# A change to a kernel

A Trainium2 kernel in raw Bass. Each change is traced through the code before it is run; then its result is given, and at the end why.

## The inputs

From the reference program:

~~~python
kernel_name = 'mk_adaln_ffn_d1_seqx_r4_1af548'
~~~

The reference program's inputs, by name, type and shape:

~~~text
x: float32 [64, 64, 256]
cond_1024: float32 [64, 256]
L0_cond_gate_w: float32 [768, 4]
L0_cond_gate_b: float32 [4]
L0_cond_time_w: float32 [256, 8]
L0_cond_time_b: float32 [8]
L0_cond_ew1: float32 [4, 256, 1024]
L0_cond_eb1: float32 [4, 1024]
L0_cond_ew2: float32 [4, 1024, 256]
L0_cond_eb2: float32 [4, 256]
L0_cond_sw1: float32 [256, 1024]
L0_cond_sb1: float32 [1024]
L0_cond_sw2: float32 [1024, 256]
L0_cond_sb2: float32 [256]
L0_ffn_index_b: int32 [512]
L0_ffn_index_t: int32 [512]
L0_ffn_sw1: float32 [128, 256]
L0_ffn_sb1: float32 [128]
L0_ffn_sw2: float32 [128, 256]
L0_ffn_sb2: float32 [128]
L0_ffn_sw3: float32 [256, 128]
L0_ffn_sb3: float32 [256]
L0_ffn_s_ln_g: float32 [128]
L0_ffn_s_ln_b: float32 [128]
L0_ffn_sg_w: float32 [1, 256]
L0_ffn_sg_b: float32 [1]
L0_ffn_eg_w: float32 [8, 256]
L0_ffn_eg_b: float32 [8]
L0_ffn_exp_bias: float32 [8]
L0_ffn_ew1: float32 [8, 128, 256]
L0_ffn_eb1: float32 [8, 128]
L0_ffn_ew2: float32 [8, 128, 256]
L0_ffn_eb2: float32 [8, 128]
L0_ffn_ew3: float32 [8, 256, 128]
L0_ffn_eb3: float32 [8, 256]
L0_ffn_sel_ln_g: float32 [128]
L0_ffn_sel_ln_b: float32 [128]
~~~

## The kernel

This version passes the check below. Parts that the changes do not touch are left out, as marked.

~~~python
from contextlib import ExitStack, contextmanager
import concourse.bass as bass
from concourse import mybir
F32 = mybir.dt.float32
F16 = mybir.dt.float16
I32 = mybir.dt.int32
ACT = mybir.ActivationFunctionType
ALU = mybir.AluOpType
AX = mybir.AxisListType
P = 128
NB, NT, D = 64, 64, 256
TOK = NB * NT
H = 1024
E, SH = 4, 4
DB, HB = D // P, H // P
HEAD = NT // 3
HP = HEAD + (NT - 2 * HEAD)
WS = 1024.0
# ... lines 19 to 31 left out
NSLOT = -(-(NR * SLOTS + sum(LEAD)) // 4) * 4
# ... lines 33 to 36 left out
XC = TOK + SEG + 2
WE = 8192
FE, FH, M = 8, 128, 512
MG = M // P
EPS = 1e-5
ROUND = 12582912.0
NJ = FE + 1
# ... lines 44 to 49 left out
FC = 512
NQ = TOK // FC
NH = 2 * NQ
# ... lines 53 to 56 left out
def program(nc, a):
    with ExitStack() as ctx:
        def sb(name, shape, dt=F32):
            return ctx.enter_context(nc.sbuf_tensor(name, shape, dt))
        def sem(name):
            return ctx.enter_context(nc.semaphore(name))
        W = sb("W", [P, (E + 1) * WE], F16)
        X = sb("X", [P, 2 * DB, XC], F16)
        acc = sb("acc", [P, DB, COLS])
        hbuf = sb("hbuf", [P, 2, 2, HB, CH], F16)
        h32 = sb("h32", [P, 4, 2 * CH])
        xs = sb("xs", [P, 2, 2 * DB, CH], F16)
        ytmp = sb("ytmp", [P, 2, DB, CH])
        ident = sb("ident", [P, P])
        onesm = sb("onesm", [P, P])
        tri = sb("tri", [P, P])
        stage = sb("stage", [P, 2, 1024])
        F0 = sb("F0", [P, 1024], F16)
        V0 = sb("V0", [P, 2, D], F16)
        w3e = sb("w3e", [P, FE, D])
# ... lines 77 to 79 left out
        vals = sb("vals", [P, MG, 4], F16)
# ... lines 81 to 86 left out
        fb1 = sb("fb1", [P, NJ])
        fb2 = sb("fb2", [P, NJ])
        gam = sb("gam", [P, 2])
# ... lines 90 to 98 left out
        xtok = X[:, :, 1:1 + TOK].rearrange("p k (b t) -> p k b t", t=NT)
# ... lines 100 to 110 left out
        oh16 = prep[:, MX:MX + MG * MX // 2].bitcast(F16).rearrange("p (g s) -> p g s", g=MG)
# ... lines 112 to 122 left out
        w30, vg, ce8w = f0w[:, 0:D], f0w[:, D:2 * D], f0w[0:FE, D:2 * D]
        late = [acc[:, 1, q * CB * BS:(q + 1) * CB * BS] for q in range(12, 15)]
        b3e, betrep, mean0, b3s = late[0][0:FE, 0:D], late[1][:, 0:P], late[1][:, P:2 * P], late[2][:, 0:D]
# ... lines 126 to 129 left out
        betm = xsw[:, 4 * NSLOT:4 * NSLOT + 2 * FE * FE].bitcast(F32).rearrange("p (e f) -> p e f", f=FE)
        yw = ytmp[:, :, :, :].rearrange("p a b c -> p (a b c)")
        lhs = yw[:, 0:260].bitcast(F16).rearrange("p (u k c) -> p u k c", u=2, k=2)
# ... lines 133 to 136 left out
        ps1 = [ctx.enter_context(nc.psum_tensor(f"ps_hidden{j}", [P, 512], F32)) for j in range(4)]
        psy2 = ctx.enter_context(nc.psum_tensor("ps_out", [P, 2, 512], F32))
        psy = [psy2[:, j, :] for j in range(2)]
        psg = ctx.enter_context(nc.psum_tensor("ps_small", [P, 512], F32))
        pst = ctx.enter_context(nc.psum_tensor("ps_turn", [P, 512], F32))
        zeros = hbuf[:, 0, 0, 0:2, :].rearrange("p h c -> p (h c)")
        def w1(e, part, db, hb):
            return W[:, bass.ds(e * WE + (part * 2048 + db * 1024 + hb * P), P)]
        def w2(e, part, hb, db):
            return W[:, bass.ds(e * WE + (4096 + part * 2048 + hb * D + db * P), P)]
        def fw(part, which, db):
            at = (part * 2 + which) * 2 * P + db * P
# ... lines 149 to 246 left out
        SW = W32[:, 0:E * WE // 2]
        def take(base, lo, shape, dt=F32):
            n = 1
            for s in shape:
                n *= s
            words = n if dt is not F16 else n // 2
            v = base[:, lo:lo + words]
            if dt is not F32:
                v = v.bitcast(dt)
            names = "abc"[:len(shape)]
            if len(shape) == 1:
                return v
            return v.rearrange(f"p ({' '.join(names)}) -> p {' '.join(names)}",
                               **{c: s for c, s in zip(names, shape)})
        GC = NJ * P
        CR, GR = 3, 6
        chl = take(SW, 0, [CR, 2 * DB, FC], F16)
        ghl = take(SW, 3072, [GR, 2, FC], F16)
        s32 = take(SW, 6144, [2, FC])
        g32 = take(SW, 7168, [2, FC])
        sq = take(SW, 8192, [2, FC])
# ... lines 268 to 273 stand in the diff
        gcg32 = take(hw, 2 * GC, [GC])
        sqg = h32[:, :, :].rearrange("p a b -> p (a b)")[:, 0:GC]
        xw = X[:, :, :].bitcast(F32)
        moe, moe2, xg = yw[:, 0:D], yw[:, D:2 * D], yw[:, 2 * D:3 * D]
        ce8 = yw[0:FE, 3 * D:4 * D]
        stf = stage[:, :, :].rearrange("p a b -> p (a b)")
        ctab = stf[0:1, 0:MX].bitcast(I32)
        rwr = take(stf, 640, [DB, 9])
        rb = stf[:, 668:677]
        eb = stf[:, 680:688]
        io8 = stf[:, 690:698]
        fb2s = stf[:, 700:701]
        rlg = stf[:, 712:721]
        rsg = stf[:, 724:733]
        rsel = stf[:, 736:744]
        rcand = stf[:, 748:756]
        roh = stf[:, 760:768]
        rm = stf[:, 772:782]
        rse = stf[:, 790:798]
        rstdg = stf[:, 800:800 + NJ]
        tmg = stf[:, 812:812 + NJ]
        rstd = stf[:, 836:836 + NQ * MG]
        tms = stf[:, 868:868 + 2 * MG]
        qms = stf[:, 876:876 + 2 * MG]
        sums2 = stf[:, 884:884 + NQ * MG]
# ... lines 299 to 304 stand in the diff
        misc_in, w3s_in, ce8_in, xg_in = sem("misc_in"), sem("w3s_in"), sem("ce8_in"), sem("xg_in")
        x_rows_in = [sem(f"x_rows_in{q}") for q in range(NQ)]
        const2_ready = sem("const2_ready")
        c_hi, c_lo = sem("c_hi"), sem("c_lo")
        s_ready, g_made, g_hi, g_ready = sem("s_ready"), sem("g_made"), sem("g_hi"), sem("g_ready")
        c_done, sq_ready = sem("c_done"), sem("sq_ready")
# ... lines 311 to 316 stand in the diff
        score_ready, diff_ready, mix_ready = sem("score_ready"), sem("diff_ready"), sem("mix_ready")
        hot2_ready, hot_turned, hot_taken, pick_mm = (sem("hot2_ready"), sem("hot_turned"), sem("hot_taken"),
                                                      sem("pick_mm"))
# ... lines 320 to 326 stand in the diff
        def product(which, j):
            n = (j + 1) // 2
            c = (j - SETS[n][0] + which * 2) * P
            return ps1[2 + n % 2][:, c:c + P]
        def centre_bank(n):
            return (ps1[3][:, :], ps1[2][:, :], psy[0][:, 0:P])[n]
        def last_bank(j):
            bank = (ps1[3][:, :], ps1[2][:, :], psy[0], pst[:, :], psg[:, :])[j // 2]
            return bank[:, j % 2 * D:(j % 2 + 1) * D]
        def row_bank(k, n):
            pair = (ps1[0], ps1[1]) if k in (5, 7) else (pst, psg)
            return pair[n // 2][:, n % 2 * D:(n % 2 + 1) * D]
        def fwg(j, which, db):
# ... lines 340 to 343 left out
        def halves(k, part):
            return chl[:, k % CR, part * DB:(part + 1) * DB, :].rearrange("p d (b t) -> p d b t", t=NT)
# ... lines 346 to 354 left out
        def stage2_loads(sp):
            def rows_in(j):
                s = (NPIECE + j) % 2
                if j < 2:
                    sp.wait_ge(r_split, NPIECE - 1 + j)
                else:
                    sp.wait_ge(xc_out[s], 16 * (j // 2))
                sp.dma_start(stage[:, s, :].rearrange("p (n d) -> p n d", d=D),
                             a["xR"][j * FC:(j + 1) * FC, :].rearrange("(n p) d -> p n d", p=P)) \
                    .then_inc(xc_in[s], 16)
            def rows_out(j):
                s = (NPIECE + j) % 2
                sp.wait_ge(xc_made, j + 1)
                sp.dma_start(a["xc"][j], stage[:, s, :]).then_inc(xc_out[s], 16)
            rows_in(0)
            for j in range(1, NQ):
                rows_in(j)
                rows_out(j - 1)
            rows_out(NQ - 1)
            for s in range(2):
                sp.wait_ge(xc_out[s], 16 * (NQ // 2))
            sp.wait_ge(key_ready, 1)
            sp.dma_start(a["keys"].rearrange("(g p) -> p g", p=P), f4[:, 8, :],
                         allow_slow_non_contiguous=True).then_inc(key_out, 16)
            sp.wait_ge(key_out, 16)
            sp.dma_start(keyrow, a["keys"].partition_broadcast(P)).then_inc(key_in, 16)
            sp.wait_ge(rows_ready, 1)
            sp.dma_start(a["gcols"].rearrange("(g p) -> p g", p=P), gcol,
                         allow_slow_non_contiguous=True).then_inc(gcol_out, 16)
            sp.wait_ge(gcol_out, 16)
            sp.dma_start(ctab, a["gcols"].unsqueeze(0)).then_inc(misc_in, 16)
            for dst, src in ((rwr, a["rw"]), (rb, a["rb"].partition_broadcast(P)),
                             (eb, a["eb"].partition_broadcast(P))):
                sp.dma_start(dst, src).then_inc(misc_in, 16)
            sp.wait_ge(ce8_out, 16)
            sp.wait_ge(summed_all, 1)
            for k in range(NQ):
                if k == NQ - 1:
                    sp.wait_ge(late_done, 2)
                sp.dma_start(xw[:, :, k * D:(k + 1) * D],
                             a["xc"][k].rearrange("p (n d) -> p n d", d=D)).then_inc(x_rows_in[k], 16)
                if k == 1:
                    sp.dma_start(fwr, a["fw"]).then_inc(fwr_in, 16)
                    sp.dma_start(w3s, a["w3t"][:, 0:D]).then_inc(w3s_in, 16)
                    sp.dma_start(ce8, a["ce8"]).then_inc(ce8_in, 16)
            out = a["out"].rearrange("(k n p) d -> p k n d", p=P, n=MG)
            for k in range(NQ):
                for h in range(2):
# ... lines 403 to 408 stand in the diff
                if k == NQ - 1:
                    act.wait_ge(late_done, 2)
                if k >= CR:
                    act.wait_ge(ab_done[1], k - CR + 1)
                nc.scalar.activation(halves(k, 0), summed(k), ACT.Copy).then_inc(c_hi, 1)
            def silu(k):
                act.wait_ge(ab_done[0], k + 1)
                if k >= 2:
                    act.wait_ge(g_made, k - 1)
                nc.scalar.activation(s32[:, k % 2, :], ps1[0][:, :], ACT.Silu,
                                     bias=fb1[:, 0:1], scale=1.0 / WS).then_inc(s_ready, 1)
            def square(k):
                act.wait_ge(c_done, k + 1)
                for n in range(MG):
                    i = nc.scalar.activation(sq[:, k % 2, n * P:(n + 1) * P], psy[k % 2][:, n * P:(n + 1) * P],
                                             ACT.Square, accum_out=sums2[:, k * MG + n:k * MG + n + 1])
                i.then_inc(sq_ready, 1)
            def g_high(k):
# ... lines 427 to 429 left out
                nc.scalar.activation(ghl[:, k % GR, 0, :], g32[:, k % 2, :], ACT.Copy,
                                     scale=1.0 / WS).then_inc(g_hi, 1)
            def gsilu(g, n):
                act.wait_ge(gab_done, g * 5 + (n + 1))
                for j in range(SETS[n][0], SETS[n][0] + SETS[n][1]):
                    i = nc.scalar.activation(sg[:, j * P:(j + 1) * P], product(0, j), ACT.Silu,
                                             bias=fb1[:, j:j + 1])
                i.then_inc(gs_ready, 1)
            def score(g):
                act.wait_ge(logit_ready, g + 1)
                nc.scalar.activation(rsg, rlg, ACT.Sigmoid).then_inc(score_ready, 1)
            def mix(g):
                act.wait_ge(diff_ready, g + 1)
# ... lines 443 to 452 stand in the diff
                act.wait_ge(sq_ready, 2 * q + 6)
                two = slice((2 * q + 4) * MG, (2 * q + 6) * MG)
                nc.scalar.activation(roots2[:, two], sums2[:, two], ACT.Sqrt, bias=epss,
                                     scale=WS * WS / FH).then_inc(root_made, 1)
            def groot(g):
                act.wait_ge(gvar_taken, g + 1)
                nc.scalar.activation(tmg, tmg, ACT.Sqrt).then_inc(groot_made, 1)
            act.wait_ge(misc_in, 4 * 16)
            cols = [act.alloc_register(f"act_column{j}") for j in range(16)]
            act.wait_ge(summed_all, 1)
            c_high(0)
            c_high(1)
            for at in range(P - ACOLS, P, 16):
                act.load(cols, ctab[0:1, at:at + 16])
                for j, x in enumerate(cols):
                    col = act.snap(x, min_val=0, max_val=COLS - 1)
                    i = nc.scalar.activation(cgT[:, :, at + j:at + j + 1], column(col), ACT.Copy)
            i.then_inc(cg_act, 1)
            for k in range(NQ):
                silu(k)
                if k + 2 < NQ:
# ... lines 474 to 483 left out
                    gsilu(0, 3)
                if k == 7:
                    mix(0)
                    gsilu(0, 4)
            root(0)
            square(NQ - 1)
            gcentre(0, 0)
            gcentre(0, 1)
            root(1)
            gcentre(0, 2)
            groot(0)
            def group(g):
                for n in range(5):
# ... lines 497 to 502 stand in the diff
            groups_of(act, group)
        def stage2_pe(pe, output_late):
            pe.wait_ge(const2_ready, 1)
            def first(k):
                pe.wait_ge(c_hi, k + 1)
                for which in range(2):
                    if k >= 1:
                        pe.wait_ge((s_ready, g_made)[which], k)
                    n = 0
                    for xp, wp in ((0, 0), (0, 1), (1, 0)):
                        if which == 0 and xp == 1:
                            pe.wait_ge(c_lo, k + 1)
                        for db in range(DB):
                            mm = pe.matmul(ps1[which][:, :], fw(wp, which, db), chl[:, k % CR, 2 * xp + db, :],
                                           start=(n == 0), stop=(n == 5))
                            n += 1
                    mm.then_inc(ab_done[which], 1)
            def centre(k):
# ... lines 521 to 525 left out
                for n in range(MG):
                    for part in range(2):
                        mm = pe.matmul(psy[k % 2][:, n * P:(n + 1) * P], ghl[:, k % GR, part, n * P:(n + 1) * P], Cm,
                                       start=(part == 0), stop=(part == 1))
                mm.then_inc(c_done, 1)
            def second(k):
                if k >= 6:
                    pe.wait_ge(row_done, 2 * (k - 1))
                elif k == 5:
                    pe.wait_ge(g_made, NQ)
                elif k >= 1:
                    pe.wait_ge(row_done, 2 * k)
                for n in range(MG):
                    for i, (gp, vp) in enumerate(((0, 0), (0, 1), (1, 0))):
                        mm = pe.matmul(row_bank(k, n), ghl[:, k % GR, gp, n * P:(n + 1) * P], V0[:, vp, :],
                                       start=(i == 0), stop=(i == 2))
                mm.then_inc(u_done, 1)
            def router(g):
                pe.wait_ge(cg_pool, g + 1)
                pe.wait_ge(cg_act, 1)
                for db in range(DB):
                    pe.matmul(ps1[2][:, P:P + 9], cgT[:, db, :], rwr[:, db, :],
                              start=(db == 0), stop=(db == DB - 1))
            def gfirst(g, s):
                if s >= 2:
                    pe.wait_ge(gg_made, g * 5 + (s - 1))
                for j in range(SETS[s][0], SETS[s][0] + SETS[s][1]):
                    for which in range(2):
                        for db in range(DB):
                            mm = pe.matmul(product(which, j), fwg(j, which, db), cgT[:, db, :],
                                           start=(db == 0), stop=(db == DB - 1))
                mm.then_inc(gab_done, 1)
            def turn_hot(g):
                pe.wait_ge(hot2_ready, g + 1)
                pe.wait_ge(gg_made, g * 5 + 4)
                pe.transpose(ps1[3][0:FE, 0:P], roh, ident[:, :]).then_inc(hot_turned, 1)
            def gcentre(g, n):
                pe.wait_ge(gg_made, g * 5 + (4, 5, 5)[n])
                if n == 0:
                    pe.wait_ge(hot_taken, g + 1)
                if n == 2:
                    pe.wait_ge(sq_ready, NQ)
                j0, m = PARTS[n]
                pe.matmul(centre_bank(n), Cm32, gg[:, j0 * P:(j0 + m) * P], start=True,
                          stop=True).then_inc(gcen_done, 1)
            def gvariance(g):
                pe.wait_ge(gsq_ready, g * 3 + 3)
                for j in range(NJ):
                    mm = pe.matmul(psy[0][:, D + j:D + j + 1], sqg[:, j * P:(j + 1) * P], onesm[:, 0:1],
                                   start=True, stop=True)
                mm.then_inc(gvar_mm, 1)
# ... lines 577 to 594 stand in the diff
                first(k)
                if k == 6:
                    pe.wait_ge(fwr_in, 16)
                    router(0)
                    gfirst(0, 0)
                    gfirst(0, 1)
                centre(k - 1)
                if k >= 4:
                    second(k - 4)
                if k == 6:
# ... lines 605 to 612 stand in the diff
            for n in range(3):
                gcentre(0, n)
            pe.wait_ge(w3s_in, 16)
            pe.wait_ge(ce8_in, 16)
            pick(0)
            second(6)
            second(7)
            gvariance(0)
            gsecond(0)
            def group(g):
                pe.wait_ge(moe_ready, g)
                router(g)
                for s in range(5):
                    gfirst(g, s)
                turn_hot(g)
# ... lines 628 to 631 left out
                gsecond(g)
            groups_of(pe, group)
        def stage2_dve(dve, link, late_store):
            def c_low(k):
                dve.wait_ge(c_hi, k + 1)
                if k == NQ - 1:
                    dve.wait_ge(late_done, 2)
                nc.vector.tensor_tensor(halves(k, 1), summed(k), halves(k, 0), ALU.subtract).then_inc(c_lo, 1)
            def gated(k):
# ... lines 641 to 644 left out
                nc.vector.scalar_tensor_tensor(g32[:, k % 2, :], ps1[1][:, :], fb2s[:, 0:1], s32[:, k % 2, :],
# ... lines 646 to 654 left out
            def rows(k):
# ... lines 656 to 659 left out
                for n in range(MG):
# ... lines 661 to 663 left out
                    if n % 2 == 1:
                        i.then_inc(row_done, 1)
# ... lines 666 to 670 left out
            def glinks(g):
                def glink(i):
                    count[0] += 1
                    i.then_inc(gstep, 1)
                    dve.wait_ge(gstep, g * total[0] + count[0])
                return glink
            def logits(g):
                dve.wait_ge(gs_ready, g * 5 + 1)
                nc.vector.tensor_tensor(rlg, ps1[2][:, P:P + 9], rb, ALU.add).then_inc(logit_ready, 1)
# ... lines 680 to 685 left out
                                                       sg[:, j * P:(j + 1) * P], ALU.add, ALU.mult)
                i.then_inc(gg_made, 1)
            def choose(g):
                glink = glinks(g)
                dve.wait_ge(score_ready, g + 1)
                glink(nc.vector.tensor_tensor(rsel, rsg[:, 1:9], eb, ALU.add))
                glink(nc.vector.tensor_reduce(rm[:, 0:1], rsel, AX.X, ALU.max))
                glink(nc.vector.scalar_tensor_tensor(rcand, rsel, rm[:, 0:1], io8, ALU.is_equal, ALU.mult))
                glink(nc.vector.tensor_reduce(rm[:, 1:2], rcand, AX.X, ALU.min))
                nc.vector.tensor_scalar(roh, io8, rm[:, 1:2], None, ALU.is_equal).then_inc(hot2_ready, 1)
                dve.wait_ge(hot2_ready, g + 1)
                glink(nc.vector.tensor_tensor(rcand, roh, rsg[:, 1:9], ALU.mult))
                glink(nc.vector.tensor_reduce(rm[:, 5:6], rcand, AX.X, ALU.add))
# ... lines 699 to 705 stand in the diff
                glink(nc.vector.tensor_scalar(rm[:, 3:4], rm[:, 6:7], 0.5, 0.5, ALU.mult, ALU.add))
                glink(nc.vector.tensor_scalar(rm[:, 4:5], rm[:, 6:7], -0.5, 0.5, ALU.mult, ALU.add))
                dve.wait_ge(xg_in, g * 16 + 16)
                glink(nc.vector.scalar_tensor_tensor(moe, c0b, rm[:, 3:4], xg, ALU.mult, ALU.add))
                glink(nc.vector.tensor_scalar(rse, roh, rm[:, 4:5], None, ALU.mult))
            def groots_in(g):
                dve.wait_ge(gvar_mm, g + 1)
                nc.vector.tensor_scalar(tmg, psy[0][:, D:D + NJ], 1.0 / FH, EPS, ALU.mult,
                                        ALU.add).then_inc(gvar_taken, 1)
            def groots(g):
                glink = glinks(g)
# ... lines 717 to 746 stand in the diff
            c_low(1)
            late_store(0)
            begin()
            for k in range(NQ):
                gated(k)
                if k + 2 < NQ:
                    c_low(k + 2)
                if k == 6:
                    ggated(0, 0)
                g_low(k)
                if k == 0:
                    late_store(1)
                if k == 4:
                    rows(0)
                if k == 5:
                    rows(1)
                if k == 6:
                    ggated(0, 1)
                    rows(2)
# ... lines 766 to 779 stand in the diff
            groots_in(0)
            groots(0)
            mixed(0)
            end()
            def group(g):
                begin()
                for n in range(5):
                    ggated(g, n)
                choose(g)
# ... lines 789 to 794 stand in the diff
            groups_of(dve, group)
        def stage2_pool(pool, link):
            pool.wait_ge(rows_ready, 1)
            link(nc.gpsimd.tensor_scalar(Cm32, ident[:, :], -1.0 / FH, None, ALU.add))
            link(nc.gpsimd.tensor_copy(Cm, Cm32))
            nc.gpsimd.memset(epss, EPS * WS * WS)
            nc.gpsimd.iota(io8, pattern=[[1, FE]], base=-FE, channel_multiplier=0,
                           allow_small_or_imprecise_dtypes=True).then_inc(const2_ready, 1)
            regs = [pool.alloc_register(f"pool_column{j}") for j in range(48)]
            groups = pool.value_load(tab[0:1, NR * ROW + 2:NR * ROW + 3], min_val=1, max_val=MGX)
            def addresses(g, at, j):
                pool.load(regs[j:j + 16], ctab[0:1, g * P + at:g * P + at + 16])
                return [pool.snap(x, min_val=0, max_val=COLS - 1) for x in regs[j:j + 16]]
# ... lines 808 to 820 left out
            def roots(q):
# ... lines 822 to 829 left out
                link(nc.gpsimd.tensor_scalar(tms, sums2[:, two], 1.0 / FH, EPS, ALU.mult, ALU.add))
# ... lines 831 to 837 left out
            def scatter(g):
                pool.wait_ge(moe_ready, g + 1)
                nc.gpsimd.indirect_dma_start(
                    out=a["out"], out_offset=bass.IndirectOffsetOnAxis(ap=sid[:, g:g + 1], axis=0),
                    in_=moe, in_offset=None, bounds_check=TOK - 1, oob_is_err=False).then_inc(scat_done, 16)
# ... lines 843 to 870 left out
        def _(sp):
            for n, (dram, place, *_) in enumerate(opening):
                sp.dma_start(place, dram).then_inc(start_in[n], 16)
                if n == 1:
                    for dst, src in ((b1[:, :], a["b1"]), (b2[:, :], a["b2"])):
                        sp.dma_start(dst, src).then_inc(first_in, 16)
            for q in range(1, 8):
                sp.dma_start(x32[:, :, q * 512:(q + 1) * 512],
                             a["xT"][:, :, q * 512:(q + 1) * 512]).then_inc(x_in[q], 16)
            for dst, src in ((gw, a["gate_w"].rearrange("(k p) e -> p k e", p=P)),
                             (tw, a["time_w"].rearrange("(k p) e -> p k e", p=P)),
                             (gb[:, :], a["gate_b"].partition_broadcast(NB)),
                             (tb[:, :], a["time_b"].partition_broadcast(NB)),
                             (fb1[:, :], a["fb1"]), (fb2[:, :], a["fb2"]), (gam[:, :], a["gam"]), (bet[:, :], a["bet"])):
                sp.dma_start(dst, src).then_inc(small_in, 16)
            sp.dma_start(cond[:, :, :], a["condT"]).then_inc(cond_in, 16)
            sp.dma_start(kint[:, 0, :], a["index_b4"]).then_inc(idx_in, 16)
            sp.dma_start(kint[:, 1, :], a["index_t4"]).then_inc(idx_in, 16)
            for dst, src in ((w30, a["w3t"][:, 0:D]), (b3s, a["b3s"].partition_broadcast(P)), (b3e, a["b3e"]),
                             (w3e[:, :, :], a["w3t"][:, D:NJ * D].rearrange("p (j d) -> p j d", d=D))):
                sp.dma_start(dst, src).then_inc(w3_in, 16)
            for n in range(NPIECE):
                if n >= 2:
                    sp.wait_ge(r_split, n - 1)
# ... lines 895 to 898 left out
                sp.dma_start(dst, src).then_inc(wr_in[n % 2], 16)
            sp.wait_ge(ce_made, 1)
            sp.dma_start(a["ce8"], ce8w).then_inc(ce8_out, 16)
            stage2_loads(sp)
        @block.scalar
        def _(act):
            def open_high(start, end):
                for n in range(start, end):
                    src, hi, lo, scale = opening[n][2:]
                    act.wait_ge(start_in[n], 16)
                    nc.scalar.activation(hi, src, ACT.Copy, scale=scale).then_inc(start_hi, 1)
# ... lines 910 to 912 left out
            def gelus(g, e, size=CH, js=range(4)):
                first = isinstance(g, int) and g == 0
                for j in js:
# ... lines 916 to 918 left out
                    for k in range(2):
                        hb = 2 * j + k
                        i = nc.scalar.activation(
                            h32[:, j, k * size:(k + 1) * size], ps1[j][:, k * size:(k + 1) * size],
                            ACT.Gelu_apprx_tanh, bias=b1[:, bass.ds(e * HB + hb, 1)], scale=1.0 / WS)
                    i.then_inc(h32_ready, 1)
            def store(g, parity):
                act.wait_ge(y_done, g + 1)
                for db in range(DB):
                    i = nc.scalar.activation(
                        atok[:, db, bass.ds(g * CB, CB), :],
                        psy[parity][:, db * CH:(db + 1) * CH].rearrange("p (b t) -> p b t", t=NT),
                        ACT.Identity, bias=b2[:, SH * DB + db:SH * DB + db + 1], scale=1.0 / WS)
                i.then_inc(y_taken, 1)
            def high_piece(e, k):
                act.wait_ge(wr_in[k % 2], e * 32 + 16 * (k // 2 + 1))
                at = k * 1024 + (2048 if k >= 2 else 0)
                nc.scalar.activation(W[:, bass.ds(e * WE + at, 1024)], stage[:, k % 2, :], ACT.Copy,
                                     scale=WS).then_inc(hi_ready, 1)
            def high_f0():
                act.wait_ge(wr_in[0], 16 * (2 * E + 1))
                nc.scalar.activation(F0[:, 0:512], stage[:, 0, 0:512], ACT.Copy, scale=WS).then_inc(hi_ready, 1)
            def high_x(q):
                act.wait_ge(x_in[q], 16)
                src, hi, lo = x_piece(q)
                nc.scalar.activation(hi, src, ACT.Copy).then_inc(x_high, 1)
# ... lines 945 to 954 left out
            nc.scalar.activation(silc[:, :, :], cond[:, :, :], ACT.Exp, scale=-1.0).then_inc(cond_exp, 1)
# ... lines 956 to 979 left out
            for g in range(9, NS1 - 1):
                gelus(g + 1, SH)
                store(g, g % 2)
                if g == 10:
                    act.wait_ge(ce_mm, 1)
                    nc.scalar.activation(V0[:, 0, :], psy[1][:, D:2 * D], ACT.Copy).then_inc(v_hi, 1)
            def expert_of(eng, r):
                return eng.value_load(tab[0:1, bass.ds(r * ROW + SLOTS, 1)], min_val=0, max_val=E - 1)
            def bias(n, e, parity, size):
# ... lines 989 to 991 left out
                for db in range(DB):
                    i = nc.scalar.activation(
                        ytmp[:, bass.ds(parity, 1), db, 0:size].rearrange("p o c -> p (o c)"),
                        psy2[:, bass.ds(parity, 1), db * size:(db + 1) * size].rearrange("p o c -> p (o c)"),
                        ACT.Identity, bias=b2[:, bass.ds(e * DB + db, 1)], scale=1.0 / WS)
# ... lines 997 to 1019 left out
        def _(pe):
            def hidden(g, e, rhs, size=CH):
                first = isinstance(g, int) and g == 0
                for j in range(4):
# ... lines 1024 to 1027 left out
                    for k in range(2):
                        hb = 2 * j + k
                        out = ps1[j][:, k * size:(k + 1) * size]
                        n = 0
                        for wp, xp in ((0, 0), (0, 1), (1, 0)):
                            for db in range(DB):
                                mm = pe.matmul(out, w1(e, wp, db, hb), rhs(xp, db),
                                               start=(n == 0), stop=(n == 5))
                                n += 1
                    mm.then_inc(l1_done, 1)
            def hidden_shared(g):
                if isinstance(g, int) and g % 2 == 0 and g >= 2:
                    pe.wait_ge(x_split, g // 2)
                hidden(g, SH, lambda xp, db: X[:, 2 * xp + db, bass.ds(g * CH + 1, CH)])
# ... lines 1042 to 1046 left out
            def output(g, e, parity, size=CH, between=None):
# ... lines 1048 to 1050 left out
                for db in range(DB):
# ... lines 1052 to 1055 left out
                    for hb in range(HB):
                        for wp, hp in ((0, 0), (0, 1), (1, 0)):
                            h = hbuf[:, bass.ds(parity, 1), hp, hb, 0:size].rearrange("p o c -> p (o c)")
                            mm = pe.matmul(out, w2(e, wp, hb, db), h, start=(n == 0), stop=(n == 3 * HB - 1))
                            n += 1
                mm.then_inc(y_done, 1)
# ... lines 1062 to 1083 left out
            for k in range(DB):
                mm = pe.matmul(psg[0:NB, 8:8 + 2 * E], silc[:, k, :], tw[:, k, :], start=(k == 0), stop=(k == DB - 1))
            mm.then_inc(gate_mm, 1)
# ... lines 1087 to 1090 left out
            pe.matmul(psg[0:NB, 8:8 + E], onesm[0:NB, 0:NB], G[:, 9, :], start=True, stop=True).then_inc(rank_mm, 1)
# ... lines 1092 to 1096 left out
            for u in range(2):
                if u == 1:
# ... lines 1099 to 1101 left out
                    pe.matmul(psy[1][:, D:2 * D], mean0, vg, start=True, stop=True)
                    for f in range(FE):
                        mm = pe.matmul(psy[1][0:FE, 0:D], betm[:, f, :], w3e[:, f, :],
                                       start=(f == 0), stop=(f == FE - 1))
                    mm.then_inc(ce_mm, 1)
                pe.wait_ge(hot_ready, u + 1)
                for part in range(2):
                    pe.matmul(psg[0:1, 0:NSLOT], lhs[:, u, part, 0:1], hot[:, u, :],
                              start=(u == 0 and part == 0), stop=(u == 1 and part == 1))
                for part in range(2):
                    mm = pe.matmul(pst[:, 0:NSLOT], lhs[:, u, part, 1:1 + P], hot[:, u, :],
                                   start=(u == 0 and part == 0), stop=(u == 1 and part == 1))
                mm.then_inc(tab_mm, 1)
# ... lines 1115 to 1134 left out
            def place():
# ... lines 1136 to 1139 left out
                pe.matmul(psg[:, 2 * MG:4 * MG], onesm[:, :], both, start=True, stop=True).then_inc(place_mm, 1)
            def pack():
                pe.wait_ge(place_ready, 1)
                for j in range(MGX):
                    for g in range(MG):
                        mm = pe.matmul(psg[:, 16 + 4 * j:20 + 4 * j], oh16[:, g, j * P:(j + 1) * P], vals[:, g, :],
                                       start=(g == 0), stop=(g == MG - 1))
                mm.then_inc(pack_mm, 1)
# ... lines 1148 to 1186 left out
            def hidden_late(n):
                at = 1 + TOK - (NL - n) * CH
                hidden(late + n, SH, lambda xp, db: X[:, 2 * xp + db, at:at + CH])
# ... lines 1190 to 1198 left out
        def _(dve):
# ... lines 1200 to 1204 left out
            def open_low(start, end):
                for n in range(start, end):
                    src, hi, lo, scale = opening[n][2:]
                    dve.wait_ge(start_hi, n + 1)
                    if scale == 1.0:
                        i = nc.vector.tensor_tensor(lo, src, hi, ALU.subtract)
                    else:
                        i = nc.vector.scalar_tensor_tensor(lo, src, scale, hi, ALU.mult, ALU.subtract)
# ... lines 1213 to 1215 left out
            def splits(g, parity, size=CH, js=range(4)):
                if not (isinstance(g, int) and g < 2):
                    dve.wait_ge(y_done, g - 1)
                for j in js:
                    dve.wait_ge(h32_ready, g * 4 + (j + 1))
                    src = h32[:, j, 0:2 * size].rearrange("p (k t) -> p k t", k=2)
                    hi, lo = (hbuf[:, bass.ds(parity, 1), part, 2 * j:2 * j + 2, 0:size]
                              .rearrange("p o k t -> p (o k) t") for part in range(2))
                    nc.vector.tensor_copy(hi, src).then_inc(h_hi, 1)
                    dve.wait_ge(h_hi, g * 4 + (j + 1))
                    nc.vector.tensor_tensor(lo, src, hi, ALU.subtract).then_inc(h_ready, 1)
# ... lines 1227 to 1236 left out
            def sums(q):
# ... lines 1238 to 1240 left out
                for r, (lo, hi) in enumerate(((0, HEAD), (HEAD, HP), (HP, NT))):
                    i = nc.vector.tensor_reduce(gsum[:, :, r, q * 8:(q + 1) * 8], v[:, :, :, lo:hi],
                                                AX.X, ALU.add)
                i.then_inc(sums_done, 1)
            def low_x(q):
                dve.wait_ge(x_high, q)
                src, hi, lo = x_piece(q)
                nc.vector.tensor_tensor(lo, src, hi, ALU.subtract).then_inc(x_split, 1)
# ... lines 1249 to 1299 left out
            link(nc.vector.tensor_reduce(G[:, 3, 1:2], G[:, 2, :], AX.X, ALU.max))
            nc.vector.tensor_scalar(G[:, 3, 0:1], G[:, 3, 1:2], -1.0, None, ALU.mult).then_inc(gate_log, 1)
            dve.wait_ge(gate_exp, 1)
            link(nc.vector.tensor_reduce(G[:, 3, 2:3], G[:, 4, :], AX.X, ALU.add))
            link(nc.vector.reciprocal(G[:, 3, 3:4], G[:, 3, 2:3]))
            link(nc.vector.tensor_scalar(G[:, 6, :], G[:, 4, :], G[:, 3, 3:4], None, ALU.mult))
            for n, (score, pick) in enumerate(((6, 7), (10, 8))):
                link(nc.vector.tensor_reduce(G[:, 11, n:n + 1], G[:, score, :], AX.X, ALU.max))
                link(nc.vector.scalar_tensor_tensor(G[:, 12, :], G[:, score, :], G[:, 11, n:n + 1], G[:, 20, :],
                                                    ALU.is_equal, ALU.mult))
                link(nc.vector.tensor_reduce(G[:, 13, n:n + 1], G[:, 12, :], AX.X, ALU.min))
# ... lines 1311 to 1332 left out
            link(nc.vector.tensor_reduce(G[:, 18, :], gcnt[:, :, :], AX.X, ALU.add))
# ... lines 1334 to 1372 left out
            link(nc.vector.tensor_reduce(even, evens, AX.X, ALU.add))
# ... lines 1374 to 1380 left out
            nc.vector.tensor_tensor(ce8w, psy[1][0:FE, 0:D], b3e, ALU.add).then_inc(ce_made, 1)
            nc.vector.tensor_tensor(V0[:, 1, :], psy[1][:, D:2 * D], V0[:, 0, :], ALU.subtract).then_inc(v_taken, 1)
# ... lines 1383 to 1402 left out
            def index():
                dve.wait_ge(idx_in, 2 * 16)
                for q in range(2):
                    dve.wait_ge(xc_out[q], 16 * (NQ // 2))
# ... lines 1407 to 1419 left out
            def compare(lo, hi):
                dve.wait_ge(key_in, 16)
                dve.wait_ge(iot_ready, 1)
                for m in range(lo, hi):
                    link(nc.vector.scalar_tensor_tensor(kcmp, keyrow, kb[:, m:m + 1], iot[:, MX - M:MX],
                                                        ALU.is_equal, ALU.mult))
                    link(nc.vector.tensor_reduce(f4[:, 0, m:m + 1], kcmp, AX.X, ALU.min))
# ... lines 1427 to 1459 left out
            def listed():
                dve.wait_ge(pack_mm, 1)
                packed = psg[:, 16:16 + 4 * MGX].rearrange("p (g v u) -> p g v u", v=2, u=2)
                link(nc.vector.tensor_reduce(f5[:, 0, :], packed[:, :, 0, :], AX.X, ALU.add))
                link(nc.vector.tensor_reduce(f5[:, 1, :], packed[:, :, 1, :], AX.X, ALU.add))
# ... lines 1465 to 1476 left out
                link(nc.vector.tensor_reduce(few, f4[0:1, 15, :], AX.X, ALU.add))
# ... lines 1478 to 1516 left out
            def extra_step(r, parity):
# ... lines 1518 to 1520 left out
                if 3 <= r < 3 + NQ:
# ... lines 1522 to 1551 left out
        def _(pool):
# ... lines 1553 to 1561 left out
            nc.gpsimd.tensor_scalar(gams[:, :], gam[:, :], WS, None, ALU.mult).then_inc(gain_ready, 1)
            link(nc.gpsimd.memset(X[:, :, 0:1], 0.0))
            link(nc.gpsimd.memset(X[:, :, 1 + TOK:XC], 0.0))
            link(nc.gpsimd.memset(onesm[:, :], 1.0))
            link(nc.gpsimd.affine_select(out=ident[:, :], in_=onesm[:, :], compare_op=ALU.is_equal, fill=0.0,
                                         base=0, pattern=[[1, P]], channel_multiplier=-1))
            link(nc.gpsimd.affine_select(out=tri[:, :], in_=onesm[:, :], compare_op=ALU.is_gt, fill=0.0,
# ... lines 1569 to 1586 left out
            link(nc.gpsimd.tensor_scalar(mean0, ident[:, :], -1.0 / FH, None, ALU.add))
            link(nc.gpsimd.tensor_scalar(betrep, onesm[:, :], bet[:, 0:1], None, ALU.mult))
            link(nc.gpsimd.memset(betm, 0.0))
            for e in range(FE):
# ... lines 1591 to 1594 left out
            def stage_columns(r, parity):
                if r == 14:
                    for q in range(2):
                        pool.wait_ge(xc_out[q], 16 * (NQ // 2))
# ... lines 1599 to 1603 left out
            def copy_columns(parity, slots):
                cols = [pool.snap(x, min_val=0, max_val=XC - SEG) for x in regs[0:slots]]
                for j in range(slots):
                    i = nc.gpsimd.tensor_copy(xs[:, parity, :, j * SEG:(j + 1) * SEG],
                                              X[:, :, bass.ds(cols[j], SEG)])
# ... lines 1609 to 1627 left out
def kernel(**inputs):
# ... lines 1629 to 1638 left out
    arrays = {
# ... lines 1640 to 1647 left out
        "fw": first.reshape(NJ, 2, FH, DB, P).transpose(4, 0, 1, 3, 2).reshape(P, NJ * 2 * DB * FH),
        "w3t": last.transpose(2, 0, 1).reshape(P, NJ * D),
        "fb1": rows(v["ffn_sb1"], v["ffn_eb1"]), "fb2": rows(v["ffn_sb2"], v["ffn_eb2"]),
        "gam": rows(v["ffn_s_ln_g"], v["ffn_sel_ln_g"]), "bet": rows(v["ffn_s_ln_b"], v["ffn_sel_ln_b"]),
        "b3s": v["ffn_sb3"], "b3e": v["ffn_eb3"],
        "rw": np.concatenate([v["ffn_sg_w"], v["ffn_eg_w"]]).T.reshape(DB, P, 9).transpose(1, 0, 2),
        "rb": np.concatenate([v["ffn_sg_b"], v["ffn_eg_b"]]), "eb": v["ffn_exp_bias"],
    }
    arrays = {n: np.ascontiguousarray(q) for n, q in arrays.items()}
    nc = bacc.Bacc("TRN2", target_bir_lowering=False, num_devices=1)
    a = {n: nc.dram_tensor(f"in_{n}", q.shape, mybir.dt.from_np(q.dtype), kind="ExternalInput").ap()
         for n, q in arrays.items()}
    a["out"] = nc.dram_tensor("out_rows", (TOK, D), F32, kind="ExternalOutput").ap()
# ... lines 1661 to 1666 stand in the diff
    got = np.asarray(r.results[0]["out_rows"]).reshape(NB, NT, D)
    return got[:, np.argsort(order), :]
~~~

## The check

Each version is built for the chip and then run in the instruction-level simulator with its race detector on. The run must end, and the outputs must be finite and agree with the reference within bounds. A version can fail by a data race, a semaphore race, a deadlock, NaN or inf, wrong values, a read of memory that it has not written, or a refusal by the build. The simulator fills memory that was never written with NaN and refuses most reads of bytes that still belong to an earlier tile.

## Change 1, to the kernel above

~~~diff
--- before.py
+++ after.py
@@ -268,6 +268,7 @@
         cgT = take(SW, 9216, [DB, P])
         w3s = take(SW, 9472, [D])
         fwr = take(SW, 9728, [NJ * 2 * DB * P])
+        mask = take(SW, 14336, [FE * P], F16)
         hw = hbuf[:, :, :, :, :].rearrange("p a b c d -> p (a b c d)").bitcast(F32)
         sg = take(hw, 0, [GC])
         gg = take(hw, GC, [GC])
@@ -299,6 +300,7 @@
         roots2 = stf[:, 916:916 + NQ * MG]
         epss = stf[:, 948:949]
         ohT = stf[0:FE, 1024:1024 + P]
+        ohT16 = take(stf, 1344, [P], F16)[0:FE, :]
         Cm32 = stf[:, 1152:1152 + P]
         Cm = take(stf, 1280, [P], F16)
         ab_done = [sem("a_done"), sem("b_done")]
@@ -311,6 +313,7 @@
         var_taken, gvar_taken = sem("var_taken"), sem("gvar_taken")
         u_done, row_done, out_done, scat_done = sem("u_done"), sem("row_done"), sem("out_done"), sem("scat_done")
         cg_act = sem("cg_act")
+        mask_out, mask_in, gmask_made = sem("mask_out"), sem("mask_in"), sem("gmask_made")
         cg_pool, fwr_in, late_done = sem("cg_pool"), sem("fwr_in"), sem("late_done")
         root_made, groot_made, root_step = sem("root_made"), sem("groot_made"), sem("root_step")
         logit_ready = sem("logit_ready")
@@ -320,7 +323,6 @@
         gab_done, gs_ready, gg_made = sem("gab_done"), sem("gs_ready"), sem("gg_made")
         gcen_done, gsq_ready, gvar_mm = sem("gcen_done"), sem("gsq_ready"), sem("gvar_mm")
         gu_done, moe_ready, gstep = sem("gu_done"), sem("moe_ready"), sem("gstep")
-        moe_step = [sem("moe_step0"), sem("moe_step1")]
         SETS = ((0, 1), (1, 2), (3, 2), (5, 2), (7, 2))
         PARTS = ((0, 4), (4, 4), (8, 1))
         MAGIC = float(0x5f3759df)
@@ -403,6 +405,11 @@
                     sp.wait_ge(row_done, 2 * k + h + 1)
                     sp.dma_start(out[:, k, 2 * h:2 * h + 2, :],
                                  xw[:, 2 * h:2 * h + 2, k * D:(k + 1) * D]).then_inc(out_done, 16)
+                if k == 2:
+                    sp.wait_ge(hot_taken, 1)
+                    sp.dma_start(a["hots"], ohT16).then_inc(mask_out, 16)
+                    sp.wait_ge(mask_out, 16)
+                    sp.dma_start(mask, a["hots"].rearrange("e t -> (e t)").partition_broadcast(P)).then_inc(mask_in, 16)
             sp.wait_ge(out_done, 16 * NH)
         def stage2_act(act):
             def c_high(k):
@@ -443,10 +450,8 @@
                 nc.scalar.activation(rm[:, 6:7], rm[:, 2:3], ACT.Tanh, scale=0.5).then_inc(mix_ready, 1)
             def gcentre(g, n):
                 act.wait_ge(gcen_done, g * 3 + (n + 1))
-                j0, j1 = PARTS[n][0], PARTS[n][0] + PARTS[n][1]
-                for lo, hi, gain in ((0, 1, 0), (1, 4, 1)) if n == 0 else ((j0, j1, 1),):
-                    nc.scalar.activation(gcg32[:, lo * P:hi * P], centre_bank(n)[:, (lo - j0) * P:(hi - j0) * P],
-                                         ACT.Copy, scale=gam[:, gain:gain + 1])
+                if n == 0:
+                    nc.scalar.activation(gcg32[:, 0:P], centre_bank(0)[:, 0:P], ACT.Copy, scale=gam[:, 0:1])
                 cols = slice(PARTS[n][0] * P, (PARTS[n][0] + PARTS[n][1]) * P)
                 nc.scalar.activation(sqg[:, cols], centre_bank(n), ACT.Square).then_inc(gsq_ready, 1)
             def root(q):
@@ -497,6 +502,10 @@
                     gsilu(g, n)
                 score(g)
                 mix(g)
+                act.wait_ge(hot_taken, g + 1)
+                nc.scalar.dma_start(a["hots"], ohT16).then_inc(mask_out, 16)
+                act.wait_ge(mask_out, g * 16 + 16)
+                nc.scalar.dma_start(mask, a["hots"].rearrange("e t -> (e t)").partition_broadcast(P)).then_inc(mask_in, 16)
                 for n in range(3):
                     gcentre(g, n)
                 groot(g)
@@ -577,18 +586,14 @@
             def pick(g):
                 pe.wait_ge(sq_ready, NQ)
                 pe.matmul(psy[1][:, D:2 * D], ohT, ce8, start=True, stop=True).then_inc(pick_mm, 1)
-            def gsecond(g, lo=0, hi=NJ):
-                if lo == 0:
-                    pe.wait_ge(gsq_ready, g * 3 + 2)
-                for j in range(lo, hi):
-                    if j == 4:
-                        pe.wait_ge(gvar_taken, g + 1)
-                    if j == 6:
-                        pe.wait_ge(row_done, 2 * NQ - 2)
-                    w = w3s if j == 0 else w3e[:, j - 1, :]
-                    mm = pe.matmul(last_bank(j), gcg32[:, j * P:(j + 1) * P], w, start=True, stop=True)
-                    if j % 2 == 1 or j == NJ - 1:
-                        mm.then_inc(gu_done, 1)
+            def gsecond(g):
+                pe.wait_ge(gsq_ready, g * 3 + 2)
+                pe.wait_ge(gmask_made, g * 3 + 3)
+                pe.matmul(last_bank(0), gcg32[:, 0:P], w3s, start=True, stop=True).then_inc(gu_done, 1)
+                for j in range(1, NJ):
+                    mm = pe.matmul(last_bank(2), gcg32[:, j * P:(j + 1) * P], w3e[:, j - 1, :],
+                                   start=(j == 1), stop=(j == NJ - 1))
+                mm.then_inc(gu_done, 1)
             first(0)
             output_late(1)
             for k in range(1, NQ):
@@ -605,8 +610,8 @@
                     gfirst(0, 2)
                     gfirst(0, 3)
                 if k == 7:
+                    turn_hot(0)
                     gfirst(0, 4)
-                    turn_hot(0)
             centre(NQ - 1)
             second(5)
             second(4)
@@ -699,7 +704,16 @@
                 nc.vector.tensor_tensor(rm[:, 2:3], rsg[:, 0:1], rm[:, 5:6], ALU.subtract).then_inc(diff_ready, 1)
             def take_hot(g):
                 dve.wait_ge(hot_turned, g + 1)
+                nc.vector.tensor_copy(ohT16, ps1[3][0:FE, 0:P])
                 nc.vector.tensor_copy(ohT, ps1[3][0:FE, 0:P]).then_inc(hot_taken, 1)
+            def gmask(g, n):
+                dve.wait_ge(gsq_ready, g * 3 + (n + 1))
+                dve.wait_ge(mask_in, g * 16 + 16)
+                lo, hi = max(PARTS[n][0], 1), PARTS[n][0] + PARTS[n][1]
+                nc.vector.scalar_tensor_tensor(gcg32[:, lo * P:hi * P],
+                                               centre_bank(n)[:, (lo - PARTS[n][0]) * P:(hi - PARTS[n][0]) * P],
+                                               gam[:, 1:2], mask[:, (lo - 1) * P:(hi - 1) * P],
+                                               ALU.mult, ALU.mult).then_inc(gmask_made, 1)
             def weights(g):
                 glink = glinks(g)
                 dve.wait_ge(mix_ready, g + 1)
@@ -717,30 +731,19 @@
                 dve.wait_ge(groot_made, g + 1)
                 glink(nc.vector.reciprocal(rstdg, tmg))
                 glink(nc.vector.tensor_tensor(rse, rse, rstdg[:, 1:NJ], ALU.mult))
+                glink(nc.vector.tensor_reduce(rm[:, 7:8], rse, AX.X, ALU.add))
                 glink(nc.vector.tensor_tensor(rstdg[:, 0:1], rstdg[:, 0:1], rm[:, 3:4], ALU.mult))
             def picked(g):
+                glink = glinks(g)
                 dve.wait_ge(pick_mm, g + 1)
-                nc.vector.tensor_scalar(moe2, psy[1][:, D:2 * D], rm[:, 4:5], None, ALU.mult).then_inc(moe_step[1], 1)
-            def mixed(g, lo=0, hi=NJ):
-                if lo == 0:
-                    dve.wait_ge(gu_done, g * 5 + 1)
-                    nc.vector.scalar_tensor_tensor(moe, last_bank(0), rstdg[:, 0:1], moe, ALU.mult,
-                                                   ALU.add).then_inc(moe_step[0], 1)
-                for j in range(max(lo, 1), hi):
-                    if j == NJ - 1:
-                        dve.wait_ge(moe_step[1], g * 5 + 5)
-                        nc.vector.tensor_tensor(moe2, moe2, moe, ALU.add).then_inc(moe_step[0], 1)
-                    if j % 2 == 0:
-                        dve.wait_ge(gu_done, g * 5 + (j // 2 + 1))
-                    if j == NJ - 1:
-                        dve.wait_ge(moe_step[0], g * 5 + 5)
-                        nc.vector.scalar_tensor_tensor(moe, last_bank(j), rse[:, j - 1:j], moe2, ALU.mult,
-                                                       ALU.add).then_inc(moe_ready, 1)
-                        continue
-                    dve.wait_ge(moe_step[j % 2], g * 5 + (j + 1) // 2)
-                    part = (moe, moe2)[j % 2]
-                    nc.vector.scalar_tensor_tensor(part, last_bank(j), rse[:, j - 1:j], part, ALU.mult,
-                                                   ALU.add).then_inc(moe_step[j % 2], 1)
+                glink(nc.vector.scalar_tensor_tensor(moe, psy[1][:, D:2 * D], rm[:, 4:5], moe, ALU.mult, ALU.add))
+            def mixed(g):
+                glink = glinks(g)
+                dve.wait_ge(gu_done, g * 2 + 1)
+                glink(nc.vector.scalar_tensor_tensor(moe, last_bank(0), rstdg[:, 0:1], moe, ALU.mult, ALU.add))
+                dve.wait_ge(gu_done, g * 2 + 2)
+                nc.vector.scalar_tensor_tensor(moe, last_bank(2), rm[:, 7:8], moe, ALU.mult,
+                                               ALU.add).then_inc(moe_ready, 1)
             dve.wait_ge(misc_in, 4 * 16)
             link(nc.vector.tensor_scalar(fb2s, fb2[:, 0:1], WS, None, ALU.mult))
             c_low(0)
@@ -766,14 +769,16 @@
                     ggated(0, 2)
                     ggated(0, 3)
                     choose(0)
+            take_hot(0)
             rows(3)
-            take_hot(0)
             ggated(0, 4)
             weights(0)
             late_roots(2)
             rows(4)
             rows(5)
             picked(0)
+            for n in range(3):
+                gmask(0, n)
             late_roots(3)
             rows(6)
             rows(7)
@@ -789,6 +794,8 @@
                 weights(g)
                 take_hot(g)
                 picked(g)
+                for n in range(3):
+                    gmask(g, n)
                 groots_in(g)
                 groots(g)
                 mixed(g)
@@ -1661,6 +1668,7 @@
     a["xc"] = nc.dram_tensor("moved_rows", (NQ, P, MG * D), F32, kind="Internal").ap()
     a["ce8"] = nc.dram_tensor("expert_rows", (FE, D), F32, kind="Internal").ap()
     a["keys"] = nc.dram_tensor("row_keys", (M,), F32, kind="Internal").ap()
+    a["hots"] = nc.dram_tensor("hot_rows", (FE, P), F16, kind="Internal").ap()
     a["gcols"] = nc.dram_tensor("gather_columns", (MX,), I32, kind="Internal").ap()
     program(nc, a)
     r = run(nc, [{f"in_{n}": q for n, q in arrays.items()}], core_ids=[0])
~~~

### Trace

1. The diff, in order.
 - New `mask` at SW words 14336 on, and `ohT16` at stf words 1344 on.
 - New semaphores `mask_out`, `mask_in`, `gmask_made`; `moe_step` is removed.
 - SP, inside its output loop at k == 2, stores `ohT16` to DRAM `hots` and broadcasts it into `mask`. ACT does the same for groups g ≥ 1.
 - ACT `gcentre` now writes only `gcg32[:, 0:P]`, plus the squares.
 - PE `gsecond` uses only `last_bank(0)` (ps1[3]) and `last_bank(2)` (ps1[2]), and waits on `gmask_made`.
 - PE `turn_hot(0)` moves before `gfirst(0, 4)`. DVE `take_hot(0)` moves before `rows(3)` and makes a second copy.
 - New DVE `gmask` reads the three centre banks. `rm[:, 7:8]` takes the sum of `rse`. `picked` and `mixed` are rewritten, with `gu_done` now 2 per group.
 - DRAM `hots` is (8, 128) F16.

2. Space. `fwr` has 9*2*2*128 = 4608 words, so it covers 9728..14336. `mask` has 1024 F16 = 512 words, so it covers 14336..14848, and SW has 4*8192/2 = 16384 words. `Cm` covers stf 1280..1344 and `ohT16` 1344..1408 of 2048. None of the other views printed on `SW` or `stf` overlaps either range. SP's writes there come after `sp.wait_ge(summed_all, 1)`, as those to `fwr` do.

3. Does the mask line up? `hots` flattened as (e t) puts expert e, token t at e*128+t. `gmask` trips: n=0 has lo=1, hi=4, bank columns 128..512, mask 0..384. n=1 has lo=4, hi=8, bank 0..512, mask 384..896. n=2 has lo=8, hi=9, bank 0..128, mask 896..1024. Expert j uses mask block j-1, as `w3e[:, j - 1, :]` does. The widths agree.

4. Is the arithmetic the same? The mask keeps one expert per token, so the accumulation over j=1..8 gives the chosen expert's product. The `rm[:, 7:8]` sum over `rse` (one nonzero entry, already times `rstdg`) gives its weight. `sqg` comes from the unmasked centre, so the variances stand. Hot values 0 and 1 are exact in F16. Values agree.

5. Does the mask transfer deadlock? SP at k=2 has waited for row_done 6, which is `rows(2)` in DVE's k == 6 body. Then `hot_taken` 1 needs `turn_hot(0)`, which waits hot2_ready 1 and gg_made 4, both produced by DVE at k == 6 from products PE issued at its own k == 6. DVE then does k=7 with `first(7)`, issued before `turn_hot(0)`. `take_hot(0)` needs nothing later. `second(4)` wants row_done 8, given by `rows(3)` right after `take_hot(0)`. `second(6)` wants 10 and `second(7)` wants 12, given by `rows(4)` and `rows(5)`, which precede `gmask`. `gmask(0, 2)` wants gsq_ready 3, from ACT after `root(1)`, whose wait is sq_ready 8. No cycle is found.

6. Semaphores shared by SP and ACT. mask_out reaches 16 from SP. ACT's first increment needs hot_taken 2, which DVE gives after `gmask(0, n)` passed mask_in 16, which itself follows SP's mask_out wait. For g=1 ACT waits 32 and DVE waits 32. The same chain protects rewrites of `ohT16`, `hots` and `mask`. The DRAM read follows the full count of 16, which is the completion the Trainium skill's DMA page asks for. Ordered.

7. Semaphores removed. `gu_done` gets 1 at j=0 and 1 at j=8, and DVE waits g*2+1 and g*2+2. The final increment in `mixed` is moe_ready. `picked`, `mixed` and the `rm[:, 7:8]` reduction use `glink`. Group 0 and later groups call the same functions, so their per-group step counts match. The removed waits on gvar_taken and row_done in `gsecond` belonged to banks psy[0], pst and psg, which `gsecond` no longer writes.

8. Banks ps1[3] and ps1[2]. `turn_hot(0)` writes ps1[3] after gg_made 4, and `gfirst(0, 4)` writes ps1[2] (n=4). `gcentre(0, 0)` rewrites ps1[3] after hot_taken 1. `gmask(0, 0)` and `gmask(0, 1)` read after ACT's gsq_ready 1 and 2, so DVE does not meet ACT there. PE's next writes to them are in `gsecond`, behind `gmask_made` 3. Those two close.

9. Bank psy[0]. `centre_bank(2)` is `psy[0][:, 0:P]`. Who writes this bank next? `gvariance` does: `pe.wait_ge(gsq_ready, g * 3 + 3)` and then nine matmuls into `psy[0][:, D + j:D + j + 1]`. Before the change the only reader of centre bank 2 was ACT, whose Square raised that same gsq_ready, so PE was behind the read. Now DVE `gmask(g, 2)` also reads `psy[0][:, 0:P]`, and its wait is `gsq_ready, g * 3 + 3`: the very value PE waits for. Both are released together.

10. Does something else order them in group 0? PE order: `pick(0)`, `second(6)` (row_done 10), `second(7)` (row_done 12), `gvariance(0)`, `gsecond(0)`. DVE order: `rows(5)` (row_done 12), `picked(0)`, `gmask(0, 0..2)`. After row_done 12, PE runs 12 matmuls and DVE runs `picked` and two masks, with no edge between. PE waits on gmask_made only in `gsecond`, after `gvariance`. DVE waits on gvar_mm only in `groots_in`, after `gmask`. So the read and the writes are unordered in both directions, in time close together.

11. Is it the same bank? psy2 is [P, 2, 512] F32, so psy[0] is one whole 2 KiB bank. The read takes columns 0..127 and the writes 256..264, on all four quadrants. The bytes are disjoint, but the Trainium skill's PSUM page says a TensorE write and a VectorE read in one bank and quadrant collide whatever the columns, and that guarding must be by bank. The old code kept this discipline: `if j == 4: pe.wait_ge(gvar_taken, g + 1)` guarded columns 0..255 against a read of columns 256 up.

12. Remaining places. For groups g ≥ 1 the PE lines 628 to 631 are left out, so the place of `gvariance` there is not seen; group 0 suffices. `gmask` takes one PSUM tensor, one SBUF tensor and a [P,1] scalar, which is legal. `last_bank(2)` accumulates with start only at j=1 and alone in its bank.

13. Weighing. Values, counts and progress hold. The one fault is the unordered pair `gmask(0, 2)` reading psy[0] and `gvariance(0)` writing psy[0], a bank conflict that no semaphore closes. The forecast is a data race of the PSUM bank kind, met in group 0.

Verdict before the run: it fails with a data race (chance of passing: 12 in 100).

### Result

The version failed with a data race.

~~~text
PsumBankConflict: PSUM bank conflict (core 0): DVE READ(ps_out) and the earlier PE WRITE(ps_out) both use PSUM bank 4, partitions 0-31, and nothing orders them: the earlier instruction is PE instruction #4975 and engine DVE is only synchronized with PE instructions through #4945.
Prior Instruction I-24585 :  PE Matmult out=[dt.float32@ps_out_set+261:[[1024, 128], [1, 1]]] in=[dt.float32@onesm_set:[[128, 128], [1, 1]], dt.float32@h32_set+640:[[2048, 128], [1, 128]]] start_tensor_calc=True stop_tensor_calc=True tile_size=(128, 128) tile_position=(0, 0) 
Current Instruction I-29646 : DVE TensorScalarPtr wait:S[mask_in]>=16 out=[dt.float32@hbuf_set+3328:[[4096, 128], [1, 128]]] in=[dt.float32@ps_out_set:[[1024, 128], [1, 128]], dt.float32@gam_set+1:[[2, 128], [1, 1]], dt.float16@W_set+29568:[[40960, 128], [1, 128]]] op0=AluOpType.mult reverse0=False op1=AluOpType.mult reverse1=False apply_transpose=False is_tensor_scalar_addr=False is_scalar_tensor_tensor=True is_tensor_tensor_scan=False negate_second_output=False  update:S[gmask_made]++1
~~~

## Trying a fix

Steps 9 to 11 found it: DVE `gmask(0, 2)` (I-29646, reading ps_out from column 0) and `gvariance(0)` (PE #4975, column 261) share bank 4; DVE is synchronized only through PE #4945. `gvariance` must wait for `gmask_made`; in later groups, `gmask` must then not wait for `pick`.

~~~diff
--- before.py
+++ after.py
@@ -580,4 +580,5 @@
             def gvariance(g):
                 pe.wait_ge(gsq_ready, g * 3 + 3)
+                pe.wait_ge(gmask_made, g * 3 + 3)
                 for j in range(NJ):
                     mm = pe.matmul(psy[0][:, D + j:D + j + 1], sqg[:, j * P:(j + 1) * P], onesm[:, 0:1],
@@ -794,7 +795,7 @@
                 weights(g)
                 take_hot(g)
-                picked(g)
                 for n in range(3):
                     gmask(g, n)
+                picked(g)
                 groots_in(g)
                 groots(g)
~~~

The third `gmask_made` increment follows the bank read, so the nine variance matmuls come after it. The new risk is a cycle. In group 0 `picked(0)` needs only `pick(0)`, issued earlier. The later groups' PE order is left out, so `gmask` goes before `picked` and works with either order of `pick` and `gvariance`. `gmask` has no `glink`, so counts stay equal. A fault hidden behind the first remains possible, though none shows in the printed lines. Chance of passing: 85 in 100.

The patched version passed the check.

The run confirms the added `gmask_made` wait for group 0; the patched version was not run on a chip. It cures the fault by putting the nine writes behind the bank read. The variance matmuls now also wait for the mask transfer. Calling `gmask(g, 2)` after `groots_in(g)` would also order the two, by `gvar_mm`; it was not tried. The move of `picked` guessed at left-out lines 628 to 631, and no run tested it alone. It is needed only if `pick` follows `gvariance` there, so the "must then not wait for `pick`" of the try holds only in that case.

## Why change 1 failed

The deciding rule is the Trainium skill's PSUM page: two engines may not use one bank and quadrant at once, even at disjoint columns. In the kernel before change 1, ACT alone read the centre product in this bank, and its Square raised the `gsq_ready` that PE awaited.

By that page a real overlap on a chip raises `PSUM_COLLISION` and can corrupt the read. Whether the two would overlap in time is not run.

The trace in hindsight. The forecast before the first run was right, by the true cause. Steps 9 and 10 decided it, and step 11 supplied the bank rule; these hold.

Step 9's last sentence, "Both are released together", is too strong. `gmask` also waits for `mask_in`, as the message shows, and PE did not wait for that before `gvariance`. The pair is unordered all the same.

Step 12 left the place of `gvariance` in later groups open because those lines are left out, and the pass does not show their order. The patched version keeps the mask transfer and the accumulation in `last_bank(2)`.

To carry over. When a change adds an engine as reader of a PSUM bank, find every access by another engine to any column of that bank in the same quadrants, and check that each is ordered before or after the new read. A semaphore raised by the old reader does not put a later access behind the new read, unless the old reader raises it behind a wait that covers the new read.
